# A change to a kernel

A Trainium2 kernel in raw Bass. Each change is traced through the code before it is run; then its result is given, and at the end why.

## The inputs

From the reference program:

~~~python
kernel_name = 'mk_adaln_d1_jaxref_r4_33bfbf'
_drawn_inputs = setup_inputs
def setup_inputs(seed: int=0):
    np.random.seed(seed)
    _w = jnp.asarray
    def _L0_attn_setup():
        import jax, jax.numpy as jnp
        import numpy as np
        EPS = 1.1920929e-07
        def _rms(x):
            return x * jax.lax.rsqrt(jnp.mean(x * x, axis=-1, keepdims=True) + EPS)
        key = jax.random.key(seed)
        k0, k1, k2, k3 = jax.random.split(key, 4)
        B, S, D, DFF = (4, 512, 512, 2048)
        x = jax.random.normal(k0, (B, S, D), dtype=jnp.float32)
        w_qkv = jax.random.normal(k1, (3 * D, D), dtype=jnp.float32) * 0.02
        w_swiglu = jax.random.normal(k2, (2 * DFF, D), dtype=jnp.float32) * 0.02
        w_out = jax.random.normal(k3, (D, DFF), dtype=jnp.float32) * 0.02
        return {'x': x, 'w_qkv': w_qkv, 'w_swiglu': w_swiglu, 'w_out': w_out}
    _L0_attn_in = _L0_attn_setup()
    def _L0_ffn_setup():
        import jax, jax.numpy as jnp
        import numpy as np
        K = 2
        def gelu(v):
            return jax.nn.gelu(v, approximate=False)
        key = jax.random.key(seed)
        ks = jax.random.split(key, 10)
        B, S, D, H, E = (4, 512, 512, 256, 8)
        SH = 2 * H
        u = lambda k_, shape, b: jax.random.uniform(k_, shape, jnp.float32, -b, b)
        return {'x': jax.random.normal(ks[0], (B, S, D), jnp.float32), 'gate_w': u(ks[1], (D, E), 1.0 / D), 'w1': u(ks[2], (E, D, H), 1.0 / D), 'b1': u(ks[3], (E, H), 1.0 / np.sqrt(D)), 'w2': u(ks[4], (E, H, D), 1.0 / H), 'b2': u(ks[5], (E, D), 1.0 / np.sqrt(H)), 'shared_w1': u(ks[6], (D, SH), 1.0 / D), 'shared_b1': u(ks[7], (SH,), 1.0 / np.sqrt(D)), 'shared_w2': u(ks[8], (SH, D), 1.0 / SH), 'shared_b2': u(ks[9], (D,), 1.0 / np.sqrt(SH))}
    _L0_ffn_in = _L0_ffn_setup()
    _L0_c = _w((lambda *s: np.random.randn(*s).astype(np.float32) * 0.05)(2, 512))
    _L0_wmod = _w((lambda *s: np.random.randn(*s).astype(np.float32) * 0.05)(512, 6 * 512) * 512 ** (-0.5))
    _d = {'L0_attn_x': _L0_attn_in['x'], 'L0_attn_w_qkv': _L0_attn_in['w_qkv'], 'L0_attn_w_swiglu': _L0_attn_in['w_swiglu'], 'L0_attn_w_out': _L0_attn_in['w_out'], 'L0_ffn_gate_w': _L0_ffn_in['gate_w'], 'L0_ffn_w1': _L0_ffn_in['w1'], 'L0_ffn_b1': _L0_ffn_in['b1'], 'L0_ffn_w2': _L0_ffn_in['w2'], 'L0_ffn_b2': _L0_ffn_in['b2'], 'L0_ffn_shared_w1': _L0_ffn_in['shared_w1'], 'L0_ffn_shared_b1': _L0_ffn_in['shared_b1'], 'L0_ffn_shared_w2': _L0_ffn_in['shared_w2'], 'L0_ffn_shared_b2': _L0_ffn_in['shared_b2'], 'L0_c': _L0_c, 'L0_wmod': _L0_wmod}
    _x0 = _d['L0_attn_x']
    _d['L0_attn_x'] = jax.random.normal(jax.random.fold_in(jax.random.key(seed), 1), (2, 2048, 512), dtype=_x0.dtype)
    del _x0
    return _d
def setup_inputs(seed=0):
    import zlib
    import numpy as np
    out = dict(_drawn_inputs(seed))
    spreads = {}
    factors = {'L0_attn_w_qkv': 8.0,
     'L0_attn_w_swiglu': 8.0,
     'L0_attn_w_out': 8.0,
     'L0_ffn_gate_w': 170.887,
     'L0_ffn_w1': 200.0,
     'L0_ffn_b1': 200.0,
     'L0_ffn_w2': 187.852,
     'L0_ffn_b2': 200.0,
     'L0_ffn_shared_w1': 200.0,
     'L0_ffn_shared_b1': 200.0,
     'L0_ffn_shared_w2': 200.0,
     'L0_ffn_shared_b2': 200.0}
    for name, (base, spread) in spreads.items():
        noise = np.random.default_rng([zlib.crc32(name.encode()), seed]).standard_normal(out[name].shape)
        drawn = base * np.exp(spread * noise) if base else spread * noise
        out[name] = jnp.asarray(drawn.astype(out[name].dtype))
    for name, factor in factors.items():
        out[name] = (out[name] * factor).astype(out[name].dtype)
    return out
~~~

## The kernel

This version passes the check below. Parts that the changes do not touch are left out, as marked.

~~~python
from collections import namedtuple
from contextlib import ExitStack
import math
import concourse.bass as bass
from concourse import mybir
F32 = mybir.dt.float32
F32R = mybir.dt.float32r
I32 = mybir.dt.int32
U32 = mybir.dt.uint32
ALU = mybir.AluOpType
ACT = mybir.ActivationFunctionType
AX_X = mybir.AxisListType.X
P = 128
TT = 512
LN_EPS = 1e-05
# ... lines 16 to 18 left out
RSQRT_MAGIC = 0x5F3759DF
EXP_LN_SET = "natural_log_exp_and_others"
SILU_SET = "silu_and_others"
GELU_SET = "gelu_and_others"
KB = 1024
# ... lines 24 to 27 left out
def build(nc, x_tok, c, wmod, w_qkv, w_swi, w_sh, w_exp, b1s, b1r, b2p, b2s, gate_w, ident, tri, rank, tokid, ebase,
          thr, jota, steps, dues, jcol_in, list0, zrows, out):
    N, D = x_tok.shape
    NT = N // TT
    NC = D // P
    NB_SEQ = c.shape[1] // NC
    T_SEQ = NT // NB_SEQ
    E = gate_w.shape[1] // NC
    NSUB = TT // P
    NG = N // P
    G_SEQ = NG // NB_SEQ
    H = b1r.shape[1] // E
    HC = H // P
    QKV_W = NC * P
    SWI_W = w_swi.shape[2]
    CHW = NC * TT
    LAST = NT - 1
    NB = w_swi.shape[0] // 2
    NB_S = w_sh.shape[0]
    MOE_W = w_sh.shape[2]
# ... lines 48 to 55 left out
    QKV0, B0, C0, S0, R0 = 0, 4, 12, 20, 24
# ... lines 57 to 67 left out
    with ctx:
        def at(name, kb, shape, dt=F32):
            return nc.alloc_sbuf_tensor_at(name, shape, dt, offset=BASE + int(kb * KB))
        def sem(name):
            return ctx.enter_context(nc.semaphore(name))
        def sems(suffix, names):
            return namedtuple("Sems", names)(*[sem(f"{n}_{suffix}") for n in names.split()])
        w_blk = at("w_blk", 32, [P, NB, 2, SWI_W], F32R)
        w_shr = at("w_shr", 96, [P, NB_S, 2, MOE_W], F32R)
        w_all = at("w_all", 0, [P, E * EXP_W], F32R)
        e_t, W_t, kv_sum, den_t = [[at(f"{n}{i}", 4 * k + 2 * i, [P, D]) for i in range(2)]
                                   for k, n in enumerate(("e_t", "W_t", "kv_sum", "den_t"))]
        rec_t = at("rec_t", 16, [P, D])
        y_t = [at(f"y_t{i}", 18 + 2 * i, [P, D]) for i in range(3)]
        w_t, kv_t = [[at(f"{n}{i}", 24 + 4 * k + 2 * i, [P, D]) for i in range(2)] for k, n in enumerate(("w_t", "kv_t"))]
        c_b = at("c_b", 0, [P, NC * NB_SEQ, P])
        hT = at("hT", 0, [P, CHW])
        hrow = at("hrow", 8, [P, NSUB, D])
        cb1, sbb, gbb, gb_t = [at(n, 24 + 2 * i, [P, D]) for i, n in enumerate(("cb1", "sbb", "gbb", "gb_t"))]
        tab_g = at("tab_g", 16, [P, NSLOT, E])
        tab_h = at("tab_h", 18.25, [P, NSLOT, E])
# ... lines 89 to 94 left out
        raw = [at(f"raw{i}", 128 + 6 * i, [P, SWI_W]) for i in range(2)]
# ... lines 96 to 99 left out
        xr = at("xr", 164, [P, 2 * NSUB, D])
        xc_hi = at("xc_hi", 180, [P, 2, D], F32R)
        xc_lo = at("xc_lo", 184, [P, 2, D], F32R)
# ... lines 103 to 109 stand in the diff
        s_t = at("s_t", 176, [P, 2, TT])
        s_hi = at("s_hi", 180, [P, 3, TT], F32R)
        s_lo = at("s_lo", 186, [P, 3, TT], F32R)
        ga_t = [at(f"ga_t{q}", 192 + 2 * q, [P, D]) for q in range(NB_SEQ)]
# ... lines 114 to 138 left out
        def sm(name, shape, dt=F32):
            n = 4
            for s in shape[1:]:
                n *= s
            t = nc.alloc_sbuf_tensor_at(name, shape, dt, offset=BASE + small[0])
            small[0] += (n + 31) // 32 * 32
            assert small[0] <= SIZE
            return t
# ... lines 147 to 150 left out
        due_t = at("due_t", 198.875, [P, 3, NSLOT], I32)
        mean_w = sm("mean_w", [P, P])
        tri_t = sm("tri_t", [P, P])
        ident_t = sm("ident_t", [P, P])
        tab_at = small[0]
        tab = nc.alloc_sbuf_tensor_at("tab", [P, 2, NSLOT], I32, offset=BASE + tab_at)
        c_t = sm("c_t", [P, NC * NB_SEQ])
        c_e = sm("c_e", [P, NC * NB_SEQ])
# ... lines 159 to 164 stand in the diff
        ms_a = sm("ms_a", [P, 2, 2])
        sd_a = sm("sd_a", [P, 2, 2])
        rk_a = sm("rk_a", [P, 2, 2])
        u_a = sm("u_a", [P, 2])
        a_a = sm("a_a", [P, 2])
        y0_a = sm("y0_a", [P, 2])
        b_a = sm("b_a", [P, 2])
        eps_t = sm("eps_t", [P, 3])
        eps_ln, eps_rms, seed_shift = eps_t[:, 0:1], eps_t[:, 1:2], eps_t[:, 2:3]
        gw_t = sm("gw_t", [P, NC * E])
        rank_t = sm("rank_t", [P, E])
# ... lines 176 to 181 left out
        var_t = sm("var_t", [P, NSUB])
        half_t = sm("half_t", [P, NSUB], I32)
        rstd = sm("rstd", [P, NSUB])
        sqv = sm("sqv", [P, NSUB])
# ... lines 186 to 188 left out
        m1, m2, fst, th = [sm(n, [P, NSUB]) for n in ("m1", "m2", "fst", "th")]
        pos_f = sm("pos_f", [P, NT * NSUB, 2])
        pos = sm("pos", [P, NSUB * 2], U32)
        dues_t = at("dues_t", 27, [P, 3, NSLOT])
        jcol = sm("jcol", [P, 1])
        blk_t = sm("blk_t", [P, 1], U32)
        pay = sm("pay", [P, NSUB, 2, 2])
        lg_rows = at("lg_rows", 196, [E, TT])
        nt_e = sm("nt_e", [P, E])
        cum_e = sm("cum_e", [P, E])
        bank = [ctx.enter_context(nc.psum_tensor(f"bank{i}", [P, TT], F32)) for i in range(8)]
# ... lines 200 to 218 stand in the diff
        n2 = sems("norm_2", "h_ok x1_ok tr_ok hT_ok logit_mm rows_ok lt_mm d_ok th_ok mask_ok rk_mm pos_ok gt_ok gt_tr gr_ok "
                         "cnt_mm tab_ok")
        lst_st = sem("lst_st")
        b_in, tb_in, gs_in = sem("b_in"), sem("tb_in"), sem("gs_in")
        b2_ok, g_st = sem("b2_ok"), sem("g_st")
        gi_in, gin_ok = sem("gi_in"), sem("gin_ok")
        lb_in, lb_tr, lb_ok = sem("lb_in"), sem("lb_tr"), sem("lb_ok")
        rw_in = [sem(f"rw_in{i}") for i in range(NR)]
        NA = 2
        sc_st = [sem(f"sc_st{i}") for i in range(NA)]
        settled, sc_go = sem("settled"), sem("sc_go")
        rt = sems("routed", "tr_ok xh_ok xl_ok up u1_ok u_ok gl_ok gt_ok gh_ok gl_lo dn og_ok gr_ok o_ok")
        PASS = {"b": 0, "c": 1, "s": 2}
        def ch(t, m):
            return t[:, m * TT:(m + 1) * TT]
        def rows(t):
            return t[:, :].rearrange("p (c n) -> p c n", c=NC)
# ... lines 236 to 243 stand in the diff
                return w_swi[j], w_blk[:, p, 0, :], w_blk[:, p, 1, :], SWI_W
            if i < R0:
                j = i - S0
                return w_sh[j], w_shr[:, j, 0, :], w_shr[:, j, 1, :], MOE_W
            e, part = (i - R0) // 2, (i - R0) % 2
            n = H if part == 0 else D
# ... lines 250 to 255 stand in the diff
        block = ctx.enter_context(nc.Block())
# ... lines 257 to 267 stand in the diff
                sp.dma_start(wmod_t[k % 3][:, :], wmod[MOD_ORDER[k]]).then_inc(wmod_in[k % 3], 16)
            def store_mod(k):
                sp.wait_ge(mod_row, k - 1)
                sp.dma_start(mod_dram[MOD_ORDER[k]], wmod_t[k % 3][0:NB_SEQ, 0:D]).then_inc(mod_st, 16)
            def store_y(g):
                sp.wait_ge(a.y_ok, g + 1)
                if g > 0:
                    sp.wait_ge(y_st, 16 * g)
                t, n = g // NSUB, g % NSUB
# ... lines 277 to 289 stand in the diff
            sp.wait_ge(gain_ok, NB_SEQ)
            sp.wait_ge(shift_ok, NB_SEQ)
            for q in range(NB_SEQ):
                sp.dma_start(mod_dram[V_CA, q:q + 1, :], gain_a[q][0:1, :]).then_inc(mod_st, 16)
                sp.dma_start(mod_dram[V_SA, q:q + 1, :], shift_a[q][0:1, :]).then_inc(mod_st, 16)
            sp.wait_ge(mod_mm, 4)
            load_wmod(3)
            load_wmod(4)
            for g in range(NG):
                if g + 2 * NSUB < NG:
                    sp.wait_ge(a.tr_ok, g + 1)
                    sp.wait_ge(xa_in, 16 * (2 + g))
                    sp.dma_start(xr[:, g % (2 * NSUB):g % (2 * NSUB) + 1, :],
                                 rows_of(g + 2 * NSUB)).then_inc(xa_in, 16)
# ... lines 304 to 307 left out
                if g == 3:
                    sp.wait_ge(mod_st, 16 * (2 * NB_SEQ + 2))
# ... lines 310 to 312 left out
                if g == 12:
                    sp.dma_start(list_dram, list0).then_inc(pad_st, 16)
                    sp.dma_start(h_dram[N:N + PADS, :], zrows).then_inc(pad_st, 16)
                    for dst, src in ((gw_t, gate_w), (b1s_t, b1s), (rank_t, rank), (tokid_t, tokid), (ebase_t, ebase)):
                        sp.dma_start(dst[:, :], src).then_inc(const_in, 16)
                if g == NG - 4:
                    sp.wait_ge(mod_st, 16 * (2 * NB_SEQ + 4))
                    sp.wait_ge(y_st, 16 * NSUB)
                    sp.dma_start(x_t[:, :], y_dram[0]).then_inc(x_in, 16)
            def load_r(src, t):
                sp.dma_start(r_t[:, :, :], tokens(src, t)).then_inc(r_in, 16)
# ... lines 324 to 430 left out
            for j in range(1, NSLOT):
                for d in range(1, NA):
                    if j >= d:
                        due = sp.value_load(due_t[0:1, d - 1, j:j + 1], min_val=16, max_val=16 * NSLOT)
                        sp.wait_ge(sc_st[(j - d) % NA], due)
                        sp.sem_inc(settled)
                if j >= NA:
                    sp.wait_ge(sc_st[j % NA], 16 * (j // NA))
                sp.sem_inc(sc_go)
            for s, n in ((y_st, 16 * NG), (pad_st, 32), (mod_st, 16 * (2 * NB_SEQ + 4)), (hT_st, 16 * NT), (x1_st, 16 * NT), (r_st, 16 * NT), (g_st, 16 * NT),
# ... lines 441 to 444 left out
        @block.gpsimd
        def _(pool):
# ... lines 447 to 453 stand in the diff
                if i >= R0:
                    src = src.rearrange("p (m n) -> p m n", n=hi.shape[2])
                nc.gpsimd.tensor_scalar(hi, src, 1.0, 1.0, ALU.mult, ALU.mult).then_inc(w_hi_ok, 1)
                pool.wait_ge(w_hi_ok, i + 1)
                nc.gpsimd.tensor_tensor(lo, src, hi.bitcast(F32), ALU.subtract).then_inc(w_ok, 1)
            def fetch(i):
                pool.wait_ge(w_ok, i - 1)
                src, _, _, n = piece_of(i)
                pool.dma_start(raw[i % 2][:, 0:n] if i < S0 else raw_4[i % 2][:, :], src).then_inc(raw_sw[i % 2], 16)
            pool.wait_ge(w_ok, B0)
            for i in range(B0, B0 + 2):
# ... lines 465 to 469 left out
            pool.wait_ge(a.mm, 3 * NG)
# ... lines 471 to 555 left out
        def _(pe):
# ... lines 557 to 570 left out
            def modulate(dst, k, lhs):
                pe.wait_ge(wmod_in[k % 3], 16 * (k // 3 + 1))
                for m in range(NC):
                    ins = nc.tensor.matmul(dst, lhs(m), wmod_t[k % 3][:, m * D:(m + 1) * D], start=(m == 0),
                                           stop=(m == NC - 1))
                ins.then_inc(mod_mm, 1)
            bank_w, bank_e, bank_kv, bank_h = bank[0:4]
            def turn_group(g):
                pe.wait_ge(a.h_ok, g + 1)
                if g > 0:
                    pe.wait_ge(a.lo_ok, g)
                if 3 <= g < 7:
                    pe.wait_ge(mod_row, g - 2)
                for m in range(NC):
                    ins = nc.tensor.transpose(bank_h[:, m * P:(m + 1) * P], xr[:, g % (2 * NSUB), m * P:(m + 1) * P],
                                              ident_t[:, :])
                ins.then_inc(a.tr_ok, 1)
            def project(g, k):
                i = 3 * g + k
                if k == 0:
                    pe.wait_ge(a.lo_ok, g + 1)
                if i >= 4:
                    g4, k4 = (i - 4) // 3, (i - 4) % 3
                    if k4 == 2:
# ... lines 595 to 605 stand in the diff
                ins.then_inc(a.mm, 1)
            def sums(g):
                pe.wait_ge(a.we_ok, 2 * g + 2)
                if g > 0:
                    pe.wait_ge(a.den_ok, g)
                for m in range(NC):
                    at_ = slice(m * P, (m + 1) * P)
                    ins = nc.tensor.matmul(bank_w[:, at_], w_t[g % 2][:, at_], tri_t[:, :], start=True, stop=True)
                ins.then_inc(a.cum, 1)
                for m in range(NC):
                    at_ = slice(m * P, (m + 1) * P)
                    ins = nc.tensor.transpose(bank_e[:, at_], e_t[g % 2][:, at_], ident_t[:, :])
                ins.then_inc(a.cum, 1)
                pe.wait_ge(a.kv_ok, g + 1)
                if g > 0:
                    pe.wait_ge(a.sum_ok, g)
                for m in range(NC):
                    at_ = slice(m * P, (m + 1) * P)
                    ins = nc.tensor.matmul(bank_kv[:, at_], kv_t[g % 2][:, at_], tri_t[:, :], start=True, stop=True)
                ins.then_inc(a.cum, 1)
            def same_rows(q):
                return lambda m: c_b[:, m * NB_SEQ + q, :]
# ... lines 628 to 646 stand in the diff
                if 1 <= g < 5:
                    pe.wait_ge(a.lo_ok, g + 2)
                    modulate(bank_h[0:NB_SEQ, :], g + 1, lambda m: c_t[:, m * NB_SEQ:(m + 1) * NB_SEQ])
            def up2(p, t, s):
                f = ffn[p]
                w = w_blk[:, place(s), :, :]
                if t == 0:
                    pe.wait_ge(w_ok, (B0 if p == "b" else C0) + s + 1)
                first = NC * (NT * PASS[p] + t) if s == 0 else None
                for half in range(2):
# ... lines 657 to 660 left out
                    from_x(bank[4 + o % 3][:, :], w, half * QKV_W, first if half == 0 else None).then_inc(f.up, 1)
            def up1(t, s):
                f = ffn["s"]
                if t == 0:
                    pe.wait_ge(w_ok, S0 + s + 1)
                if s >= 2:
                    pe.wait_ge(f.act_ok, NB_S * t + s - 1)
                from_x(bank[4 + s % 2][:, :], w_shr[:, s, :, :], 0, NC * (NT * PASS["s"] + t) if s == 0 else None).then_inc(f.up, 1)
            def down(p, t, s, w, col, nb):
# ... lines 670 to 672 left out
                for g in range(NSUB):
                    if s == 0:
# ... lines 675 to 678 left out
                        elif g == 0:
                            pe.wait_ge(a.den_ok, NG)
# ... lines 681 to 780 left out
            def slot_down(j, at_e):
# ... lines 782 to 786 left out
                for m in range(HC):
                    tok = slice(m * P, (m + 1) * P)
                    hi = w_all[:, bass.ds(at_e + 2 * MOE_W + m * 2 * D, D)]
                    lo = w_all[:, bass.ds(at_e + 2 * MOE_W + m * 2 * D + D, D)]
# ... lines 791 to 841 left out
            for j in range(NSLOT):
# ... lines 843 to 848 left out
                slot_down(j, at_e[j])
                if j + 3 < NSLOT:
# ... lines 851 to 858 stand in the diff
                n_chain[0] += 1
                ins.then_inc(act_chain, 1)
                act.wait_ge(act_chain, n_chain[0])
            def split(ready, count):
# ... lines 863 to 875 stand in the diff
                    act.wait_ge(a.mm, 3 * (g - 1))
                nc.scalar.activation(xc_hi[:, g % 2, :], bank[3][:, :], ACT.Copy).then_inc(a.hi_ok, 1)
            def square_h(g):
                act.wait_ge(a.h_ok, g + 1)
# ... lines 880 to 885 stand in the diff
                act.wait_ge(a.ms_ok, 2 * g + k)
                nc.scalar.activation(junk[1][:, :], bank[4 + i % 4][:, :], ACT.Square,
                                     accum_out=ms_a[:, g % 2, k:k + 1]).then_inc(a.ms_ok, 1)
            def seed(g):
                act.wait_ge(a.ms_ok, 2 * g + 2)
                act.wait_ge(a.r_ok, g // NSUB + 1)
                then(nc.scalar.activation(sd_a[:, g % 2, :], ms_a[:, g % 2, :], ACT.Ln, bias=eps_rms,
                                          scale=r2_a[:, g // NSUB % 2, g % NSUB:g % NSUB + 1]))
                nc.scalar.activation(sd_a[:, g % 2, :], sd_a[:, g % 2, :], ACT.Exp, scale=-0.5).then_inc(a.seed_ok, 1)
            def exponential(g, k, dst):
                i = 3 * g + k
                act.wait_ge(a.rk_ok, g + 1)
                if g >= 2:
                    act.wait_ge(a.cum, 3 * (g - 2) + k + 1)
                    act.wait_ge(a.kv_ok, g - 1)
                nc.scalar.activation(dst[g % 2][:, :], bank[4 + i % 4][:, :], ACT.Exp,
                                     scale=rk_a[:, g % 2, k:k + 1]).then_inc(a.we_ok, 1)
            def sum_kv(g):
                act.wait_ge(a.cum, 3 * (g + 1))
                act.wait_ge(a.sum_ok, g)
                if g >= 2:
                    act.wait_ge(a.y_ok, g - 1)
                if g % G_SEQ == 0:
                    ins = nc.scalar.activation(kv_sum[g % 2][:, :], bank[2][:, :], ACT.Copy)
                else:
                    for m in range(NC):
                        at_ = slice(m * P, (m + 1) * P)
                        ins = nc.scalar.activation(kv_sum[g % 2][:, at_], bank[2][:, at_], ACT.Identity,
                                                   bias=kv_sum[(g - 1) % 2][:, (m + 1) * P - 1:(m + 1) * P])
                ins.then_inc(a.sum_ok, 1)
            def reciprocal(g):
                act.wait_ge(a.den_ok, g + 1)
                act.wait_ge(a.y_ok, g)
                then(nc.scalar.activation(rec_t[:, :], den_t[g % 2][:, :], ACT.Ln, scale=SEED_SCALE))
                nc.scalar.activation(rec_t[:, :], rec_t[:, :], ACT.Exp, scale=-1.0,
                                     bias=seed_shift).then_inc(a.rec_ok, 1)
# ... lines 922 to 948 stand in the diff
                if 1 <= g < 5:
                    take_row(g + 1)
                if g == NG - 2:
                    split(x_in, 16)
            def block_bc(p, t, s):
                f = ffn[p]
                act.wait_ge(f.up, 2 * (NB * t + s) + 1)
                nc.scalar.activation(act_t[:, s % 2, :], bank[4 + 2 * s % 3][:, :], ACT.Silu).then_inc(f.act_ok, 1)
                act.wait_ge(f.s_ok, NB * t + s + 1)
                nc.scalar.activation(s_hi[:, s % 3, :], s_t[:, s % 2, :], ACT.Copy).then_inc(f.sh_ok, 1)
            def block_s(t, s):
# ... lines 960 to 963 left out
                nc.scalar.activation(s_t[:, s % 2, :], bank[4 + s % 2][:, :], ACT.Gelu,
                                     bias=b1s_t[:, s:s + 1]).then_inc(f.act_ok, 1)
# ... lines 966 to 968 left out
                nc.scalar.activation(s_hi[:, (NB_S * t + s) % 3, :], s_t[:, s % 2, :], ACT.Copy).then_inc(f.sh_ok, 1)
            def take_hT(u, g):
                act.wait_ge(n2.tr_ok, NSUB * u + g + 1)
# ... lines 972 to 974 left out
                nc.scalar.activation(rows(hT)[:, :, g * P:(g + 1) * P],
                                     norm_bank(u)[:, :].rearrange("p (m n) -> p m n", m=NC), ACT.Copy).then_inc(n2.hT_ok, 1)
            def take_logits(u):
                act.wait_ge(n2.logit_mm, u + 1)
                nc.scalar.activation(lg_rows[:, :], norm_bank(u)[0:E, :], ACT.Copy).then_inc(n2.rows_ok, 1)
# ... lines 980 to 1058 left out
            def slot_o(j):
# ... lines 1060 to 1062 left out
                nc.scalar.activation(p_t[j % 2][:, :], bank_o[j % 2][:, :], ACT.Copy,
                                     scale=gate_t[:, j:j + 1]).then_inc(rt.og_ok, 1)
# ... lines 1065 to 1080 left out
        def _(dve):
# ... lines 1082 to 1086 left out
            def then(ins):
                n_chain[0] += 1
                ins.then_inc(dve_chain, 1)
                dve.wait_ge(dve_chain, n_chain[0])
            dve.wait_ge(c_exp, 1)
            then(nc.vector.tensor_scalar(c_e[:, :], c_e[:, :], 1.0, None, ALU.add))
            then(nc.vector.reciprocal(c_e[:, :], c_e[:, :]))
            nc.vector.tensor_tensor(c_t[:, :], c_t[:, :], c_e[:, :], ALU.mult).then_inc(c_silu, 1)
# ... lines 1095 to 1146 stand in the diff
            def columns_lo(g):
                dve.wait_ge(a.hi_ok, g + 1)
                nc.vector.tensor_tensor(xc_lo[:, g % 2, :], bank[3][:, :], xc_hi[:, g % 2, :].bitcast(F32),
                                        ALU.subtract).then_inc(a.lo_ok, 1)
            def scales(g):
                t, n = g // NSUB, g % NSUB
                dve.wait_ge(a.r_ok, t + 1)
                dve.wait_ge(a.ms_ok, 2 * g + 2)
                then(nc.vector.tensor_scalar(u_a[:, :], ms_a[:, g % 2, :], r2_a[:, t % 2, n:n + 1], RMS_EPS, ALU.mult,
                                             ALU.add))
                dve.wait_ge(a.seed_ok, g + 1)
                sd = sd_a[:, g % 2, :]
                then(nc.vector.tensor_tensor(a_a[:, :], sd, sd, ALU.mult))
                then(nc.vector.tensor_tensor(y0_a[:, :], sd, r_pair[:, t % 2, n, :], ALU.mult))
                then(nc.vector.scalar_tensor_tensor(out=b_a[:, :], in0=a_a[:, :], scalar=-0.5, in1=u_a[:, :], op0=ALU.mult,
                                                    op1=ALU.mult))
                nc.vector.scalar_tensor_tensor(out=rk_a[:, g % 2, :], in0=b_a[:, :], scalar=1.5, in1=y0_a[:, :],
                                               op0=ALU.add, op1=ALU.mult).then_inc(a.rk_ok, 1)
            def k_times_v(g):
                t, n = g // NSUB, g % NSUB
                dve.wait_ge(a.mm, 3 * g + 3)
                dve.wait_ge(a.we_ok, 2 * g + 1)
                if g >= 2:
                    dve.wait_ge(a.cum, 3 * (g - 1))
                nc.vector.scalar_tensor_tensor(out=kv_t[g % 2][:, :], in0=bank[4 + (3 * g + 2) % 4][:, :],
                                               scalar=r_pair[:, t % 2, n, 0:1], in1=w_t[g % 2][:, :], op0=ALU.mult,
                                               op1=ALU.mult).then_inc(a.kv_ok, 1)
            def in_chunks(t):
                return t[:, :].rearrange("p (c n) -> p c n", c=NC)
            def denominator(g):
                dve.wait_ge(a.cum, 3 * g + 1)
                dve.wait_ge(a.den_ok, g)
                if g % G_SEQ == 0:
                    then(nc.vector.tensor_scalar(W_t[g % 2][:, :], bank[0][:, :], W_EPS, None, ALU.add))
                else:
                    sum_before = in_chunks(W_t[(g - 1) % 2])[:, :, P - 1:P].broadcast_to([P, NC, P])
                    then(nc.vector.tensor_tensor(in_chunks(W_t[g % 2]), in_chunks(bank[0]), sum_before, ALU.add))
                dve.wait_ge(a.cum, 3 * g + 2)
                nc.vector.scalar_tensor_tensor(out=den_t[g % 2][:, :], in0=bank[1][:, :], scalar=1.0, in1=W_t[g % 2][:, :],
                                               op0=ALU.add, op1=ALU.mult).then_inc(a.den_ok, 1)
            def quotient(g):
                dve.wait_ge(a.rec_ok, g + 1)
                dve.wait_ge(a.sum_ok, g + 1)
                if g >= 3:
                    dve.wait_ge(y_st, 16 * (g - 2))
                y = y_t[g % 3][:, :]
                n_chain[0] += 1
                nc.vector.tensor_tensor(den_t[g % 2][:, :], den_t[g % 2][:, :], rec_t[:, :], ALU.mult).then_inc(dve_chain, 1)
# ... lines 1195 to 1230 stand in the diff
                        if t + 1 < NT:
                            for m in range(2):
                                ins = statistics(NSUB * (t + 1) + m)
                            then(ins)
                        roots(t)
# ... lines 1236 to 1243 stand in the diff
                f = ffn[p]
                dve.wait_ge(f.up, 2 * (NB * t + s) + 2)
                dve.wait_ge(f.act_ok, NB * t + s + 1)
                nc.vector.tensor_tensor(s_t[:, s % 2, :], act_t[:, s % 2, :], bank[4 + (2 * s + 1) % 3][:, :],
                                        ALU.mult).then_inc(f.s_ok, 1)
                dve.wait_ge(f.sh_ok, NB * t + s + 1)
                nc.vector.tensor_tensor(s_lo[:, s % 3, :], s_t[:, s % 2, :], s_hi[:, s % 3, :].bitcast(F32),
                                        ALU.subtract).then_inc(f.sl_ok, 1)
# ... lines 1252 to 1566 left out
def kernel(**inputs):
# ... lines 1568 to 1571 left out
    B, S, D = x.shape
    nc_, n = D // P, B * S
    E, _, H = inputs["L0_ffn_w1"].shape
# ... lines 1575 to 1578 left out
    w_qkv = np.asarray(inputs["L0_attn_w_qkv"]).T
    w_qkv = np.concatenate([w_qkv[:, D:2 * D], w_qkv[:, 0:D], w_qkv[:, 2 * D:]], axis=1).reshape(nc_, P, 3 * D)
# ... lines 1581 to 1594 left out
    first = [32 * KB // 4 + e * 4096 for e in range(4)] + [0, 4096] + [96 * KB // 4, 112 * KB // 4]
# ... lines 1596 to 1631 left out
~~~

## The check

Each version is built for the chip and then run in the instruction-level simulator with its race detector on. The run must end, and the outputs must be finite and agree with the reference within bounds. A version can fail by a data race, a semaphore race, a deadlock, NaN or inf, wrong values, a read of memory that it has not written, or a refusal by the build. The simulator fills memory that was never written with NaN and refuses most reads of bytes that still belong to an earlier tile.

## Change 1, to the kernel above

~~~diff
--- before.py
+++ after.py
@@ -103,7 +103,7 @@
         gain_a = [at(f"gain_a{q}", 188 + 4 * q, [P, D]) for q in range(NB_SEQ)]
         shift_a = [at(f"shift_a{q}", 190 + 4 * q, [P, D]) for q in range(NB_SEQ)]
         junk = [at(f"junk{i}", 200 + 2 * i, [P, D]) for i in range(2)]
-        raw_q = [raw[0], raw[1]] + [at(f"raw_q{i}", 92 + 6 * i, [P, SWI_W]) for i in range(2)]
+        raw_q = at("raw_q", 92, [P, NC, SWI_W])
         wmod_t = [at(f"wmod_t{i}", k, [P, CHW]) for i, k in enumerate((148, 156, 140))]
         r_t = at("r_t", 164, [P, NSUB, D])
         act_t = at("act_t", 172, [P, 2, TT])
@@ -159,6 +159,8 @@
         stat_a = sm("stat_a", [P, 2, NSUB, 6])
         mv_a = sm("mv_a", [P, 2, NSUB, 2])
         rs_a = sm("rs_a", [P, 2, NSUB])
+        va_a = sm("va_a", [P, 2, NSUB])
+        sv_a = sm("sv_a", [P, 2, NSUB])
         ss_a = sm("ss_a", [P, 2, NSUB])
         r_pair = sm("r_pair", [P, 2, NSUB, 2])
         r2_a = sm("r2_a", [P, 2, NSUB])
@@ -200,19 +202,21 @@
         b_qk, b_x = bank[6], bank[7]
         const_in, c_in, turn_in = sem("const_in"), sem("c_in"), sem("turn_in")
         wmod_in = [sem(f"wmod_in{v}") for v in range(3)]
-        raw_in = [sem(f"raw_in{i}") for i in range(4)]
+        raw_in = [sem(f"raw_in{i}") for i in range(2)]
+        part_in = [sem(f"part_in{k}") for k in range(3)]
+        part_hi, part_ok = sem("part_hi"), sem("part_ok")
         raw_sw = [sem("raw_sw0"), sem("raw_sw1")]
         w_hi_ok, w_ok = sem("w_hi_ok"), sem("w_ok")
         set_ok = sem("set_ok")
         c_exp, c_silu = sem("c_exp"), sem("c_silu")
         mod_mm, mod_row, gain_ok, shift_ok = [sem(n) for n in ("mod_mm", "mod_row", "gain_ok", "shift_ok")]
         mod_st = sem("mod_st")
-        xa_in, x_in, r_in = sem("xa_in"), sem("x_in"), sem("r_in")
+        x0_in, xa_in, x_in, r_in = sem("x0_in"), sem("xa_in"), sem("x_in"), sem("r_in")
         r_st, x1_st, out_st = sem("r_st"), sem("x1_st"), sem("out_st")
         xh_ok, xl_ok = sem("xh_ok"), sem("xl_ok")
         y_st, hT_st, pad_st = sem("y_st"), sem("hT_st"), sem("pad_st")
         hr_st = sem("hr_st")
-        a = sems("first", "h_ok sq_ok r_ok tr_ok hi_ok lo_ok mm ms_ok seed_ok rk_ok we_ok kv_ok cum den_ok sum_ok rec_ok y_ok")
+        a = sems("first", "h_ok va_ok sv_ok sq_ok ss_ok r_ok tr_ok hi_ok lo_ok mm ms_ok seed_ok rk_ok we_ok kv_ok cum den_ok sum_ok rec_ok y_ok")
         act_chain, pool_chain, dve_chain = sem("act_chain"), sem("pool_chain"), sem("dve_chain")
         ffn = {p: sems(p, "up act_ok s_ok sh_ok sl_ok dn ev_ok") for p in "bcs"}
         bc_in, r0_ok = sem("bc_in"), sem("r0_ok")
@@ -236,8 +240,6 @@
         def tokens(dram, t):
             return dram[t * TT:(t + 1) * TT, :].rearrange("(g p) d -> p g d", p=P)
         def piece_of(i):
-            if i < B0:
-                return w_qkv[i], w_blk[:, 1 + i, 0, :], w_blk[:, 1 + i, 1, :], SWI_W
             if i < S0:
                 j = i - B0
                 p = place(j % NB)
@@ -250,6 +252,10 @@
             at_ = E_PLACE[e] * KB // 4 + part * 2 * MOE_W
             both = w_all[:, at_:at_ + 2 * MOE_W].rearrange("p (m k n) -> p m k n", k=2, n=n)
             return w_exp[e, part], both[:, :, 0, :], both[:, :, 1, :], MOE_W
+        def part_of(h):
+            k, two = h // 2, slice(h % 2 * 2, h % 2 * 2 + 2)
+            cols = slice(k * D, (k + 1) * D)
+            return raw_q[:, two, cols], w_blk[:, 1 + two.start:1 + two.stop, 0, cols], w_blk[:, 1 + two.start:1 + two.stop, 1, cols]
         SP_PIECES = 8
         def norm_bank(u):
             return b_x if u < LAST else bank[6]
@@ -257,11 +263,12 @@
         @block.sync
         def _(sp):
             def piece(i):
-                if i >= B0:
-                    sp.wait_ge(w_ok, max(i - 1, B0))
+                sp.wait_ge(w_ok, max(i - 1, B0))
                 src, _, _, n = piece_of(i)
-                place_ = raw_q[i] if i < B0 else raw[i % 2]
-                sp.dma_start(place_[:, 0:n], src).then_inc(raw_in[i if i < B0 else i % 2], 16)
+                sp.dma_start(raw[i % 2][:, 0:n], src).then_inc(raw_in[i % 2], 16)
+            def load_part(k):
+                sp.dma_start(raw_q[:, :, k * D:(k + 1) * D],
+                             w_qkv.rearrange("m p n -> p m n")[:, :, k * D:(k + 1) * D]).then_inc(part_in[k], 16)
             def rows_of(g, n=1):
                 return x_tok[g * P:(g + n) * P, :].rearrange("(g p) d -> p g d", p=P)
             def load_wmod(k):
@@ -277,13 +284,15 @@
                 dst = y_dram[t].rearrange("p (c n) -> p c n", c=NC)[:, :, n * P:(n + 1) * P]
                 sp.dma_start(dst, y_t[g % 3][:, :].rearrange("p (c n) -> p c n", c=NC)).then_inc(y_st, 16)
             sp.dma_start(c_t[:, :], c).then_inc(c_in, 16)
-            sp.dma_start(xr[:, 0:NSUB, :], rows_of(0, NSUB)).then_inc(xa_in, 16)
             load_wmod(0)
             load_wmod(1)
+            sp.dma_start(xr[:, 0:1, :], rows_of(0)).then_inc(x0_in, 16)
             for dst, src in ((ident_t, ident), (tri_t, tri)):
                 sp.dma_start(dst[:, :], src).then_inc(turn_in, 16)
-            for i in range(B0):
-                piece(i)
+            load_part(0)
+            sp.dma_start(xr[:, 1:NSUB, :], rows_of(1, NSUB - 1)).then_inc(xa_in, 16)
+            load_part(1)
+            load_part(2)
             load_wmod(2)
             sp.wait_ge(xa_in, 16)
             sp.dma_start(xr[:, NSUB:2 * NSUB, :], rows_of(NSUB, NSUB)).then_inc(xa_in, 16)
@@ -447,7 +456,7 @@
             def split_piece(i):
                 _, hi, lo, n = piece_of(i)
                 if i < SP_PIECES:
-                    pool.wait_ge(raw_in[i % 2], 16 * (i // 2))
+                    pool.wait_ge(raw_in[i % 2], 16 * (i // 2 - 1))
                 else:
                     pool.wait_ge(raw_sw[i % 2], 16 * ((i - SP_PIECES) // 2 + 1))
                 src = raw[i % 2][:, 0:n] if i < S0 else raw_4[i % 2][:, :]
@@ -595,11 +604,9 @@
                         pe.wait_ge(a.kv_ok, g4 + 1)
                     else:
                         pe.wait_ge(a.we_ok, 2 * g4 + k4 + 1)
-                if i == 3:
-                    pe.wait_ge(shift_ok, NB_SEQ)
                 for m in range(NC):
-                    if i == 0:
-                        pe.wait_ge(w_ok, m + 1)
+                    if g == 0 and m % 2 == 0:
+                        pe.wait_ge(part_ok, 2 * k + m // 2 + 1)
                     tok = slice(m * P, (m + 1) * P)
                     ins = by_tokens(bank[4 + i % 4][:, :], xc_hi[:, g % 2, tok], xc_lo[:, g % 2, tok],
                                     w_blk[:, 1 + m, :, :], k * D, m == 0, m == NC - 1)
@@ -628,19 +635,24 @@
             pe.wait_ge(c_silu, 2)
             modulate(bank[0][:, :], 0, same_rows(0))
             modulate(bank[1][:, :], 1, same_rows(0))
-            modulate(bank[2][:, :], 0, same_rows(1))
             pe.wait_ge(turn_in, 32)
             turn_group(0)
-            modulate(bank[7][:, :], 1, same_rows(1))
             for g in range(NG):
                 project(g, 0)
+                if g == 1:
+                    pe.wait_ge(gain_ok, 1)
+                    modulate(bank[0][:, :], 1, same_rows(1))
                 if 0 < g and g + 1 < NG:
                     turn_group(g + 1)
                 project(g, 1)
                 if g == 0:
+                    modulate(bank[2][:, :], 0, same_rows(1))
+                    project(g, 2)
                     turn_group(1)
+                    continue
                 if g == 1:
                     pe.wait_ge(gain_ok, NB_SEQ)
+                    pe.wait_ge(shift_ok, NB_SEQ)
                 if g >= 1:
                     sums(g - 1)
                 project(g, 2)
@@ -851,8 +863,8 @@
                     at_e.append(expert(j + 3))
         @block.scalar
         def _(act):
+            nc.scalar.preload_act_table_set(EXP_LN_SET)
             act.wait_ge(c_in, 16)
-            nc.scalar.preload_act_table_set(EXP_LN_SET)
             nc.scalar.activation(c_e[:, :], c_t[:, :], ACT.Exp, scale=-1.0).then_inc(c_exp, 1)
             n_chain = [0]
             def then(ins):
@@ -863,13 +875,16 @@
                 act.wait_ge(ready, count)
                 for m in range(NC):
                     nc.scalar.activation(ch(x_hi, m), ch(x_t, m), ACT.Copy).then_inc(xh_ok, 1)
-            def weights_hi(i):
-                act.wait_ge(raw_in[i], 16)
-                _, hi, _, n = piece_of(i)
-                nc.scalar.activation(hi, raw_q[i][:, 0:n], ACT.Copy).then_inc(w_hi_ok, 1)
+            def weights_hi(h):
+                raw_, hi, _ = part_of(h)
+                act.wait_ge(part_in[h // 2], 16)
+                ins = nc.scalar.activation(hi, raw_, ACT.Copy).then_inc(part_hi, 1)
+                if h == 5:
+                    act.wait_ge(part_hi, 6)
+                    act.sem_inc(w_hi_ok, B0)
             def take_shift(q):
                 act.wait_ge(mod_mm, 2 * (q + 1))
-                nc.scalar.activation(shift_a[q][:, :], bank[1 if q == 0 else 7][:, :], ACT.Copy).then_inc(shift_ok, 1)
+                nc.scalar.activation(shift_a[q][:, :], bank[1 if q == 0 else 0][:, :], ACT.Copy).then_inc(shift_ok, 1)
             def columns_hi(g):
                 act.wait_ge(a.tr_ok, g + 1)
                 if g >= 2:
@@ -880,6 +895,15 @@
                 act.wait_ge(a.sq_ok, g)
                 nc.scalar.activation(junk[0][:, :], xr[:, g % (2 * NSUB), :], ACT.Square,
                                      accum_out=ss_a[:, g // NSUB % 2, g % NSUB:g % NSUB + 1]).then_inc(a.sq_ok, 1)
+            def seed_spread(t, first=0, end=NSUB):
+                act.wait_ge(a.va_ok, t + 1 if (t, first) == (0, 0) else t + 2)
+                then(nc.scalar.activation(sv_a[:, 0, first:end], va_a[:, t % 2, first:end], ACT.Ln))
+                nc.scalar.activation(sv_a[:, 0, first:end], sv_a[:, 0, first:end], ACT.Exp, scale=-0.5).then_inc(a.sv_ok, 1)
+            def seed_root(t):
+                act.wait_ge(a.sq_ok, NSUB * (t + 1))
+                act.wait_ge(a.r_ok, t)
+                then(nc.scalar.activation(sv_a[:, 1, :], ss_a[:, t % 2, :], ACT.Ln, bias=eps_rms, scale=1.0 / D))
+                nc.scalar.activation(sv_a[:, 1, :], sv_a[:, 1, :], ACT.Exp, scale=-0.5).then_inc(a.ss_ok, 1)
             def square(g, k):
                 i = 3 * g + k
                 act.wait_ge(a.mm, i + 1)
@@ -922,27 +946,41 @@
             def take_row(k):
                 act.wait_ge(mod_mm, k + 3)
                 nc.scalar.activation(wmod_t[k % 3][0:NB_SEQ, 0:D], bank[3][0:NB_SEQ, :], ACT.Copy).then_inc(mod_row, 1)
+            seed_spread(0, 0, 1)
             weights_hi(0)
-            take_shift(0)
             weights_hi(1)
             columns_hi(0)
+            take_shift(0)
             weights_hi(2)
             weights_hi(3)
-            take_shift(1)
-            for g in range(NSUB):
-                square_h(g)
+            seed_spread(0, 1, NSUB)
+            weights_hi(4)
+            weights_hi(5)
+            square_h(0)
             for g in range(NG):
                 square(g, 0)
                 if g + 1 < NG:
                     columns_hi(g + 1)
+                if g == 0:
+                    for n in range(1, NSUB):
+                        square_h(n)
+                    seed_root(0)
+                if g == 2:
+                    take_shift(1)
                 t, n = g // NSUB + 1, g % NSUB
+                if t < NT and n == 0 and g > 0:
+                    seed_spread(t)
                 if t < NT and n in (1, 2):
                     square_h(NSUB * t + 2 * n - 2)
                     square_h(NSUB * t + 2 * n - 1)
+                    if n == 2:
+                        seed_root(t)
                 square(g, 1)
                 seed(g)
                 exponential(g, 0, w_t)
                 exponential(g, 1, e_t)
+                if g == 0:
+                    seed_spread(1)
                 if g >= 1:
                     sum_kv(g - 1)
                     reciprocal(g - 1)
@@ -1095,52 +1133,65 @@
             dve.wait_ge(c_silu, 1)
             nc.vector.tensor_copy(c_b[:, :, :], c_t[:, :].rearrange("p (k o) -> p k o", o=1).broadcast_to(
                 [P, NC * NB_SEQ, P])).then_inc(c_silu, 1)
-            def rsqrt(dst, var, half, tmp_):
-                then(nc.vector.tensor_scalar(half, var.bitcast(I32), 1, None, ALU.logical_shift_right))
-                then(nc.vector.tensor_scalar(dst.bitcast(I32), half, -1.0, float(RSQRT_MAGIC), ALU.mult, ALU.add))
-                for _ in range(3):
-                    then(nc.vector.tensor_tensor(tmp_, dst, dst, ALU.mult))
-                    then(nc.vector.scalar_tensor_tensor(out=tmp_, in0=tmp_, scalar=-0.5, in1=var, op0=ALU.mult,
-                                                        op1=ALU.mult))
-                    then(nc.vector.scalar_tensor_tensor(out=dst, in0=tmp_, scalar=1.5, in1=dst, op0=ALU.add,
-                                                        op1=ALU.mult))
             def split(g):
                 for m in range(NC):
                     dve.wait_ge(xh_ok, g + m + 1)
                     nc.vector.tensor_tensor(ch(x_lo, m), ch(x_t, m), ch(x_hi, m).bitcast(F32),
                                             ALU.subtract).then_inc(xl_ok, 1)
-            def weights_lo(i):
-                dve.wait_ge(w_hi_ok, i + 1)
-                _, hi, lo, n = piece_of(i)
-                nc.vector.tensor_tensor(lo, raw_q[i][:, 0:n], hi.bitcast(F32), ALU.subtract).then_inc(w_ok, 1)
+            def weights_lo(h):
+                raw_, hi, lo = part_of(h)
+                dve.wait_ge(part_hi, h + 1)
+                nc.vector.tensor_tensor(lo, raw_, hi.bitcast(F32), ALU.subtract).then_inc(part_ok, 1)
+                if h == 5:
+                    dve.wait_ge(part_ok, 6)
+                    dve.sem_inc(w_ok, B0)
             def take_gain(q):
                 dve.wait_ge(mod_mm, 1 + 2 * q)
                 nc.vector.tensor_scalar(gain_a[q][:, :], bank[2 * q][:, :], 1.0, None, ALU.add).then_inc(gain_ok, 1)
             def statistics(g):
-                dve.wait_ge(xa_in, 16 * (1 if g < NSUB else 2 if g < 2 * NSUB else g - 2 * NSUB + 3))
+                if g == 0:
+                    dve.wait_ge(x0_in, 16)
+                else:
+                    dve.wait_ge(xa_in, 16 * (1 if g < NSUB else 2 if g < 2 * NSUB else g - 2 * NSUB + 3))
                 return nc.vector.bn_stats(stat_a[:, g // NSUB % 2, g % NSUB, :], xr[:, g % (2 * NSUB), :])
-            def deviations(t):
-                for n in range(NSUB):
+            def deviations(t, first=0, end=NSUB):
+                for n in range(first, end):
                     ins = nc.vector.bn_aggr(mv_a[:, t % 2, n, :], stat_a[:, t % 2, n, :])
                 then(ins)
-                then(nc.vector.tensor_scalar(var_t[:, :], mv_a[:, t % 2, :, 1], LN_EPS, None, ALU.add))
-                rsqrt(rs_a[:, t % 2, :], var_t[:, :], half_t[:, :], sqv[:, :])
+                nc.vector.tensor_scalar(va_a[:, t % 2, first:end], mv_a[:, t % 2, first:end, 1], LN_EPS, None,
+                                        ALU.add).then_inc(a.va_ok, 1)
+            def one_step(dst, seed_, of):
+                step = sqv[:, 0:dst.shape[1]]
+                then(nc.vector.tensor_tensor(step, seed_, seed_, ALU.mult))
+                then(nc.vector.scalar_tensor_tensor(out=step, in0=step, scalar=-0.5, in1=of, op0=ALU.mult, op1=ALU.mult))
+                then(nc.vector.scalar_tensor_tensor(out=dst, in0=step, scalar=1.5, in1=seed_, op0=ALU.add, op1=ALU.mult))
+            def spread(t, first=0, end=NSUB):
+                dve.wait_ge(a.sv_ok, t + 1 if (t, first) == (0, 0) else t + 2)
+                dve.wait_ge(a.va_ok, t + 1 if (t, first) == (0, 0) else t + 2)
+                one_step(rs_a[:, t % 2, first:end], sv_a[:, 0, first:end], va_a[:, t % 2, first:end])
             def norm(g):
                 t, n = g // NSUB, g % NSUB
                 q = t // T_SEQ
                 row = xr[:, g % (2 * NSUB), :]
                 dve.wait_ge(gain_ok, q + 1)
-                dve.wait_ge(shift_ok, q + 1)
                 then(nc.vector.scalar_tensor_tensor(out=row, in0=row, scalar=mv_a[:, t % 2, n, 0:1], in1=gain_a[q][:, :],
                                                     op0=ALU.subtract, op1=ALU.mult))
-                nc.vector.scalar_tensor_tensor(out=row, in0=row, scalar=rs_a[:, t % 2, n:n + 1], in1=shift_a[q][:, :],
+                if g > 0:
+                    dve.wait_ge(shift_ok, q + 1)
+                    shift(g)
+            def shift(g):
+                t, n = g // NSUB, g % NSUB
+                row = xr[:, g % (2 * NSUB), :]
+                by = shift_a[t // T_SEQ] if g > 0 else bank[1]
+                nc.vector.scalar_tensor_tensor(out=row, in0=row, scalar=rs_a[:, t % 2, n:n + 1], in1=by[:, :],
                                                op0=ALU.mult, op1=ALU.add).then_inc(a.h_ok, 1)
             def roots(t):
                 dve.wait_ge(a.sq_ok, NSUB * (t + 1))
                 pair = r_pair[:, t % 2, :, :]
                 then(nc.vector.tensor_scalar(var_t[:, :], ss_a[:, t % 2, :], 1.0 / D, RMS_EPS, ALU.mult, ALU.add))
-                rsqrt(rstd[:, :], var_t[:, :], half_t[:, :], sqv[:, :])
-                then(nc.vector.tensor_copy(pair[:, :, 0], rstd[:, :]))
+                dve.wait_ge(a.ss_ok, t + 1)
+                one_step(rstd[:, :], sv_a[:, 1, :], var_t[:, :])
+                nc.vector.tensor_copy(pair[:, :, 0], rstd[:, :])
                 then(nc.vector.tensor_scalar(pair[:, :, 1], rstd[:, :], -1.0, None, ALU.mult))
                 nc.vector.scalar_tensor_tensor(out=r2_a[:, t % 2, :], in0=rstd[:, :], scalar=1.0 / D, in1=rstd[:, :],
                                                op0=ALU.mult, op1=ALU.mult).then_inc(a.r_ok, 1)
@@ -1195,36 +1246,52 @@
                 then(nc.vector.tensor_tensor(y, kv_sum[g % 2][:, :], rec_t[:, :], ALU.mult))
                 nc.vector.scalar_tensor_tensor(out=y, in0=den_t[g % 2][:, :], scalar=2.0, in1=y, op0=ALU.subtract,
                                                op1=ALU.mult, reverse0=True).then_inc(a.y_ok, 1)
-            for g in range(NSUB):
-                ins = statistics(g)
-            then(ins)
-            deviations(0)
-            weights_lo(0)
+            then(statistics(0))
+            deviations(0, 0, 1)
+            spread(0, 0, 1)
             take_gain(0)
             norm(0)
+            weights_lo(0)
+            dve.wait_ge(mod_mm, 2)
+            shift(0)
             weights_lo(1)
             columns_lo(0)
             weights_lo(2)
             weights_lo(3)
             for g in range(1, NSUB):
-                norm(g)
+                ins = statistics(g)
+            then(ins)
+            deviations(0, 1, NSUB)
+            weights_lo(4)
+            weights_lo(5)
+            spread(0, 1, NSUB)
+            norm(1)
+            columns_lo(1)
+            norm(2)
+            norm(3)
             roots(0)
+            scales(0)
+            for m in range(NSUB):
+                ins = statistics(NSUB + m)
+            then(ins)
+            deviations(1)
             take_gain(1)
-            for g in range(NG):
+            for g in range(1, NG):
                 t, n = g // NSUB + 1, g % NSUB
-                if g >= 1:
-                    k_times_v(g - 1)
+                k_times_v(g - 1)
                 if g >= 2:
                     quotient(g - 2)
                 if g == NG - 1:
                     split(0)
                 if t < NT:
                     if n == 0:
-                        for m in range(0 if g == 0 else 2, NSUB):
+                        for m in range(2, NSUB):
                             ins = statistics(NSUB * t + m)
                         then(ins)
                         deviations(t)
                     elif n < 3:
+                        if n == 1:
+                            spread(t)
                         norm(NSUB * t + 2 * n - 2)
                         norm(NSUB * t + 2 * n - 1)
                     else:
@@ -1236,8 +1303,7 @@
                 if g + 1 < NG:
                     columns_lo(g + 1)
                 scales(g)
-                if g >= 1:
-                    denominator(g - 1)
+                denominator(g - 1)
             k_times_v(NG - 1)
             quotient(NG - 2)
             def block_bc(p, t, s):
~~~

### Trace

**Step 1. Inventory, in diff order.**
- `raw_q` becomes one tile at 92 KiB, `[P, NC, SWI_W]`.
- `va_a` and `sv_a` are new small tiles.
- Semaphores: `raw_in` shrinks to 2; `part_in` (3), `part_hi`, `part_ok`, `x0_in`, `va_ok`, `sv_ok` and `ss_ok` are new.
- `piece_of` loses its QKV case; `part_of(h)` gives two row chunks by one column third, h = 0..5.
- SP: `piece` serves only i >= B0, `load_part` is new, and group 0 of x loads alone.
- Pool: the `raw_in` wait becomes `16 * (i // 2 - 1)`.
- PE `project`: the `shift_ok` wait at i == 3 goes, and `part_ok` waits replace `w_ok`.
- PE main: sequence 1's gain goes to bank 2 after `project(0, 1)`; its shift goes to bank 0 at g == 1; a `shift_ok` wait is added at g == 1.
- ACT: the table preload moves up; `weights_hi(h)`, `seed_spread` and `seed_root` are new; `take_shift(1)` reads bank 0 and moves into g == 2.
- DVE: `rsqrt` is replaced by a seed and `one_step`; `norm` is split with `shift`; the prologue is reordered; the loop starts at g = 1.

**Step 2. Space and shapes.** With D = 512, NC = 4, and `raw` tiles 6 KiB apart for SWI_W = 1536 floats, `raw_q` takes 4 × 6144 = 24576 bytes, KiB 92 to 116. `w_blk` starts at 32 with 12 KiB per block, so blocks 1 to 4 are KiB 44 to 92. The hi and lo targets touch but do not overlap the raw source. The small area grows by 64 bytes; its total is not printed.

**Step 3. Can a weight piece be split before its raw data arrives?** SP's first piece is i = 4, into `raw[0]`, giving `raw_in[0]` = 16; Pool waits 16 × (2 − 1) = 16. For i = 6 both give 32. SP waits `w_ok >= 4`, which `weights_lo(5)` raises only after `part_ok >= 6`. ACT raises `w_hi_ok` by 4 after `part_hi >= 6`. The counts meet.

**Step 4. Do the `part_ok` waits match `part_of`?** Column third k holds h = 2k (chunks 0, 1) and 2k + 1 (chunks 2, 3). `project(0, k)` waits 2k + 1 at m = 0 and 2k + 2 at m = 2. For k = 2 that is 5 and 6. Each wait covers the chunks read next.

**Step 5. Bank 1 now has two readers. Can they collide?** DVE `shift(0)` reads `bank[1]` after `mod_mm >= 2`, and ACT `take_shift(0)` reads it too. The Trainium skill's PSUM page counts two engines reading one bank and quadrant at once as a collision. ACT issues `columns_hi(0)` first; that waits `tr_ok >= 1`, PE's `turn_group(0)` waits `h_ok >= 1`, and that increment is `shift(0)`'s own completion. The reads are ordered. Each DVE instruction here has only one PSUM input.

**Step 6. The new seeds' counts.** `va_ok` goes 1 for `deviations(0,0,1)`, 2 for `deviations(0,1,4)`, 3 for `deviations(1)`. `seed_spread` and `spread` wait 1, then 2, then t + 2 = 3 for t = 1. `sv_ok` follows the same numbers. Could `seed_spread(1)` overwrite `sv_a[:, 0, :]` too early? It waits `va_ok >= 3`, which DVE raises after `spread(0, 1, NSUB)` finished through `then`. For the middle case t = 2, `deviations(2)` comes at g = 4, after `spread(1)` at g = 1. `seed_root(t)` waits `r_ok >= t`, so the last `roots` has read `sv_a[:, 1, :]`. Who fills `eps_rms` before `seed_root(0)` lies in omitted lines.

**Step 7. Does the prologue run?** DVE `spread(0,0,1)` needs `sv_ok` 1, ACT's first action. `norm(0)` needs `gain_ok` 1 from `take_gain(0)`, `mod_mm >= 1`. `columns_lo(0)` needs `hi_ok` 1. PE runs `project(0,0)` and `project(0,1)`, puts the sequence 1 gain in bank 2 (`mod_mm` = 3), runs `project(0,2)` and `turn_group(1)`; `a.mm` = 3. ACT's `square(0, 0)` needs `mm >= 1`, and `columns_hi(1)` needs `tr_ok` 2, hence `h_ok` 2 from `norm(1)`. That norm needs `shift_ok` 1, which ACT gave earlier. DVE `roots(0)` needs `ss_ok` 1 from `seed_root(0)`, after four squares. `take_gain(1)` waits `mod_mm >= 3`, met, so `gain_ok` becomes 2. This part flows.

**Step 8. Reuse of xr slot 0.** SP reloads it after `gain_ok >= 2`. `take_gain(1)` follows `roots(0)`, which waits `sq_ok >= 4`, so the squares of slots 0 to 3 are finished.

**Step 9. Who supplies the second `shift_ok`, and when?** PE at g = 1 runs `project(1, 0)`, giving `a.mm` = 4. It waits `gain_ok >= 1` and issues the shift matmuls into bank 0, giving `mod_mm` = 4. Then come `turn_group(2)` and `project(1, 1)`, giving `a.mm` = 5. Next come

`pe.wait_ge(gain_ok, NB_SEQ)`
`pe.wait_ge(shift_ok, NB_SEQ)`

with NB_SEQ = 2. The printed increment of `shift_ok` is in `take_shift`: `take_shift(0)` gives 1, and the second is `if g == 2: take_shift(1)` in ACT's loop. Only past this wait does PE issue `sums(0)` (`a.cum` 1 to 3) and `project(1, 2)` (`a.mm` = 6).

**Step 10. Can ACT reach g == 2 meanwhile?** At g = 1 it runs `square(1, 0)` on `mm >= 4`, `columns_hi(2)` and `square(1, 1)` on `mm >= 5`. Then come `seed(1)`, the two exponentials, and `sum_kv(0)`, which begins `act.wait_ge(a.cum, 3 * (g + 1))`, that is `a.cum >= 3`. The count is 0, because `sums(0)` lies behind PE's wait. Even past that, `square(2, 0)` comes before `take_shift(1)` and waits `a.mm >= 7`, while `a.mm` stays at 5.

The cycle is PE at `shift_ok >= 2`, ACT at `a.cum >= 3`, with `take_shift(1)` behind ACT's wait and `sums(0)` behind PE's. DVE cannot break it: `k_times_v(0)` can run on `mm >= 3`, but `denominator(0)` needs `a.cum >= 1`, and DVE never increments `shift_ok`. SP also waits there on `shift_ok >= NB_SEQ`.

**Step 11. Would the wait have a purpose?** `sums(0)` writes bank 0, which `take_shift(1)` must read first. The wait protects that read, but the reader comes one loop turn too late. No timing avoids this, since both waits lie in program order on their engines.

**Step 12. Weighing.** The parts, seed counts, bank 1 reads and xr reuse close. The cycle of steps 9 and 10 is certain on every schedule and comes in the second group, before any output is written. Omitted lines leave the `eps_rms` order open, but nothing printed makes it fail earlier. The forecast is a deadlock between PE and ACT.

Verdict before the run: it deadlocks (chance of passing: 3 in 100).

### Result

The version failed with a data race.

~~~text
RaceCondition: Single-core race (core 0)
WRITE(e_t0_52) without proper synchronization with prior op READ(c_b_68) which is PE instruction #69, but this WRITE is only synchronized with PE instructions through #56.
Prior Instruction I-2823 :  PE Matmult wait:S[wmod_in1]>=16 out=[dt.float32@bank0_set:[[512, 128], [1, 512]]] in=[dt.float32@wmod_t1_101_set:[[2048, 128], [1, 512]], dt.float32@c_b_68_set+128:[[1024, 128], [1, 128]]] start_tensor_calc=True stop_tensor_calc=False tile_size=(128, 128) tile_position=(0, 0) 
Current Instruction I-17105 : ACT Activation wait:S[rk_ok_first]>=1 out=[dt.float32@e_t0_52_set:[[512, 128], [1, 512]]] in=[dt.float32@bank5_set:[[512, 128], [1, 512]], 0, dt.float32@rk_a_172_set+1:[[4, 128], [1, 1]], 0] func=ActivationFunctionType.Exp  update:S[we_ok_first]++1
~~~

## Trying a fix

The message sets PE #69, the first matmul of `modulate(bank[0][:, :], 1, same_rows(1))`, against ACT's `exponential(0, 1, e_t)`. `c_b` fills KiB 0 to 4 and `e_t0` KiB 0 to 2. Before that write ACT has waited at most for `tr_ok >= 2` in `columns_hi(1)`, so for PE through #56, the end of `turn_group(1)`. The change moved the shift matmuls behind the twelve of `project(1, 0)`. A repair can read `c_b` before `turn_group(1)`; bank 0 is free there after `gain_ok >= 1`. Raising `e_t0`'s wait instead would hold up group 0's exponential for a later group. Steps 9 and 10 hold too: `take_shift(1)` must also precede `sum_kv(0)`, so it moves to `g == 1`.

~~~diff
--- before.py
+++ after.py
@@ -640,7 +640,4 @@
             for g in range(NG):
                 project(g, 0)
-                if g == 1:
-                    pe.wait_ge(gain_ok, 1)
-                    modulate(bank[0][:, :], 1, same_rows(1))
                 if 0 < g and g + 1 < NG:
                     turn_group(g + 1)
@@ -649,4 +646,6 @@
                     modulate(bank[2][:, :], 0, same_rows(1))
                     project(g, 2)
+                    pe.wait_ge(gain_ok, 1)
+                    modulate(bank[0][:, :], 1, same_rows(1))
                     turn_group(1)
                     continue
@@ -966,5 +965,5 @@
                         square_h(n)
                     seed_root(0)
-                if g == 2:
+                if g == 1:
                     take_shift(1)
                 t, n = g // NSUB + 1, g % NSUB
~~~

`tr_ok >= 2` now covers every read of `c_b`, and `gain_ok >= 1` is raised before `turn_group(0)`. `mod_mm` still reaches 3 and then 4. ACT raises `shift_ok` to 2 at g = 1 before it waits for `a.cum >= 3`, so PE reaches `sums(0)`, whose write of bank 0 follows ACT's read. What remains is a second hidden fault, most likely in the fill of `eps_rms` or the left-out piece loads. The printed counts close, so a pass is likelier than not. Chance of passing: 79 in 100.

The patched version passed the check.

The run confirms that the moved product and the earlier `take_shift(1)` together leave neither the race nor a deadlock; neither move was tested alone, and the patched version was not run on a chip. The patch cures the fault by moving the read, with bank 0 kept. It gives up the product's place beside group 1: `turn_group(1)` now stands behind four more matmuls. "the twelve of `project(1, 0)`" and #56 as the end of `turn_group(1)` rest on `by_tokens`, whose lines are left out, so both are likely.

## Why change 1 failed

The rule is in the Trainium skill's overview page: engines are ordered only by semaphores. In the passing kernel every `same_rows` product stood before `project(0, 0)`, so ACT's wait on `a.mm` covered them. A chip is exposed too: if ACT writes first, sequence 1's shift is computed from exponentials (not run).

The trace in hindsight. Step 9 went wrong by omission. It traced the sequence 1 shift into bank 0 and followed only its semaphores, never its operand `c_b[:, m * NB_SEQ + q, :]`. Step 2 placed `raw_q`, blocks 1 to 4 of `w_blk` and the small area, but not `c_b` or `e_t`. Neither asked whether the moved matmul's input was still intact. Step 7 also has a slip without effect: `seed_spread(0, 0, 1)` is not ACT's first action, since the table preload and the `c_e` exponential come before it.

Step 12 therefore ranked wrongly. The race lies at ACT's turn g == 0, ahead of the deadlock at g == 1.

The deadlock of steps 9 and 10 holds in the printed code, though no run shows it. The patched version does not have it: `take_shift(1)` now stands ahead of `sum_kv(0)`, and the fourth `mod_mm` comes before `turn_group(1)`.

To carry over. When a change moves a read later in an engine's program, compare the byte range of each operand with every tile that overlaps it, and check that the next write of those bytes is ordered after the read at its new place.
